# A change to a kernel

A Trainium2 kernel in Tile for eight cores. Each change is traced through the code before it is run; then its result is given, and at the end why.

## The inputs

From the reference program:

~~~python
kernel_name = 'mk_seq_preln_d1_jaxref_r8_f9361c'
~~~

The reference program's inputs, by name, type and shape, before any split over the cores:

~~~text
L0_attn_hidden_states: bfloat16 [4, 512, 512]
L0_attn_q_weight: bfloat16 [512, 512]
L0_attn_q_scale: bfloat16 [512]
L0_attn_k_weight: bfloat16 [128, 512]
L0_attn_k_scale: bfloat16 [128]
L0_attn_v_weight: bfloat16 [128, 512]
L0_attn_v_scale: bfloat16 [128]
L0_attn_o_weight: bfloat16 [512, 512]
L0_attn_o_scale: bfloat16 [512]
L0_ffn_w1: bfloat16 [1792, 512]
L0_ffn_mean_w1: bfloat16 [1792, 512]
L0_ffn_w2: bfloat16 [512, 1792]
L0_ffn_mean_w2: bfloat16 [512, 1792]
L0_ffn_w3: bfloat16 [1792, 512]
L0_ffn_mean_w3: bfloat16 [1792, 512]
~~~

## The kernel

This version passes the check below. Lines that stand in the diff are not repeated here, as marked.

~~~python
from contextlib import ExitStack
import concourse.bass as bass
from concourse import masks, mybir
AX = ("core_a", "core_b", "hbm")
G8 = [list(range(8))]
F32 = mybir.dt.float32
BF = mybir.dt.bfloat16
F16 = mybir.dt.float16
ALU = mybir.AluOpType
ACT = mybir.ActivationFunctionType
X = mybir.AxisListType.X
HID = 512
INTER = 1792
SHI = INTER // 8
MSC = 256.0
BIG = 1.0e30
def input_shard_spec():
    return {
        "L0_attn_hidden_states": (("core_a", "core_b"), None, None),
        "L0_attn_o_weight": (AX, None),
        "L0_attn_o_scale": (AX,),
        "L0_ffn_w1": (AX, None),
        "L0_ffn_mean_w1": (AX, None),
        "L0_ffn_w3": (AX, None),
        "L0_ffn_mean_w3": (AX, None),
        "L0_ffn_w2": (AX, None),
        "L0_ffn_mean_w2": (AX, None),
    }
def kernel(tc, ins, outs):
    nc = tc.nc
    out = outs[0]
    A = {k.replace("L0_attn_", "").replace("L0_ffn_", "f_"): v for k, v in ins.items()}
    ENG = mybir.EngineType
# ... lines 34 to 40 stand in the diff
        psv = es.enter_context(tc.psum_pool(name="psv", bufs=1))
        pss = es.enter_context(tc.psum_pool(name="pss", bufs=1))
        es.enter_context(tc.manual_schedule(engines={ENG.PE, ENG.Activation, ENG.DVE, ENG.Pool, ENG.SP}))
        x = A["hidden_states"]
        x_all = const.tile([128, 4, HID], BF, name="x_all")
# ... lines 46 to 61 stand in the diff
            nc.sync.dma_start(out=fw[:, w, :, :], in_=A["f_w" + nm][:, :].rearrange("(c p) f -> p c f", p=112))
            nc.sync.dma_start(out=fm[:, w, :, :], in_=A["f_mean_w" + nm][:, :].rearrange("(c p) f -> p c f", p=112))
        fw2 = const.tile([128, 896], BF, name="fw2")
# ... lines 65 to 70 stand in the diff
        wz = const.tile([128, 512], BF, name="wz")
# ... lines 72 to 98 stand in the diff
            nc.vector.bn_stats(out=st[:], in_=xt)
            return st
        def rstd2(sts, nm):
            n = len(sts)
            mv = wk2.tile([128, n, 2], F32, name="mv" + nm)
            for i, st in enumerate(sts):
                nc.vector.bn_aggr(out=mv[:, i, :], in_=st[:])
            ve = wk2.tile([128, n], F32, name="ve" + nm)
            nc.vector.tensor_scalar(out=ve[:], in0=mv[:, :, 1], scalar1=1e-5, scalar2=None, op0=ALU.add)
# ... lines 108 to 145 stand in the diff
                                    op0=ALU.subtract, op1=ALU.mult)
            return xn
        def xtrans(t, xn):
# ... lines 149 to 218 stand in the diff
        part = const.tile([128, 4], F32, name="part")
        nc.gpsimd.memset(part[:], 0.0)
# ... lines 221 to 227 stand in the diff
            def one(r, j):
                def f():
                    ps = psm.tile([128, 512], F32, name="mps", tag="mx")
                    nc.tensor.matmul(ps[:], lhsT=QT[32 * j:32 * j + 16, a, r, qt * 128:(qt + 1) * 128],
                                     rhs=KT[32 * j:32 * j + 16, a, :], start=True, stop=True)
                    nc.vector.tensor_reduce(out=mp[:, r, 32 * j + 16:32 * j + 17], in_=ps[:], axis=X, op=ALU.max,
                                            negate=True)
                return f
            return [one(r, j) for r in range(4) for j in range(4)]
        def T(qt, a):
            mp = mpads[qt * 2 + a]
            tq = pss.tile([128, 4, 128], BF, name="tq", tag="ms")
            for r in range(4):
                nc.tensor.transpose(tq[:, r, :], mp[:, r, :], idb[:])
            q2 = wk2.tile([128, 4, 128], F16, name="q2")
            nc.vector.scalar_tensor_tensor(out=q2[:], in0=tq[:], scalar=1.0 / MSC,
                                           in1=QT[:, a, :, qt * 128:(qt + 1) * 128], op0=ALU.mult, op1=ALU.add)
            Q2[qt, a] = q2
        attn, PT, PVt = {}, {}, {}
        def E(qt, a):
            def one(jp, kt):
                def f():
                    q2 = Q2[qt, a]
                    ps = psx.tile([128, 2, 512], F32, name="sps", tag="ex")
                    for jl in range(2):
                        j = 2 * jp + jl
                        nc.tensor.matmul(ps[:, jl, :], lhsT=KT[32 * j:32 * j + 17, a, kt * 128:(kt + 1) * 128],
                                         rhs=q2[32 * j:32 * j + 17, :, :], start=True, stop=True)
                    p = wkp.tile([128, 2, 4, 128], BF, name="p")
                    nc.scalar.activation(out=p[:], in_=ps[:].rearrange("p j (r q) -> p j r q", r=4), func=ACT.Exp)
# ... lines 258 to 274 stand in the diff
                attn[qt] = atn
            at, pv = attn[qt], PVt[qt, a]
            rec = wk2.tile([128, 16, 1], F32, name="rec")
# ... lines 278 to 363 stand in the diff
            tp = pss.tile([128, 4, 128], BF, name="atp", tag="ms")
            for k in range(4):
                nc.tensor.transpose(tp[:, k, :], at[:, k * 128:(k + 1) * 128], idb[:])
            atT = wk2.tile([128, 4, 128], BF, name="atT")
            nc.vector.tensor_copy(out=atT[:], in_=tp[:])
            HT[qt] = atT
        def tail_b(qt):
            atT = HT[qt]
            yp = pss.tile([128, 8, 64], F32, name="yp", tag="ms")
            for k in range(4):
                nc.tensor.matmul(yp[:], lhsT=atT[:, k, :], rhs=Wo[:, :, k, :], start=k == 0, stop=k == 3)
            x1 = wk2.tile([128, HID], F32, name="x1")
            nc.vector.tensor_tensor(out=x1[:], in0=yp[:].rearrange("p r h -> p (r h)"), in1=x_own[:, qt, :], op=ALU.add)
            X1[qt] = x1
            mv, rs = rstd2([stats(x1[:], "c")], "c")
            return mv, rs
        def tail_c(qt, mv, rs):
            h = wk2.tile([128, HID], BF, name="h")
            nc.vector.tensor_scalar(out=h[:], in0=X1[qt][:], scalar1=mv[:, 0, 0:1], scalar2=rs[:, 0:1],
                                    op0=ALU.subtract, op1=ALU.mult)
            tp = pss.tile([128, 4, 128], BF, name="htp", tag="ms")
            for k in range(4):
                nc.tensor.transpose(tp[:, k, :], h[:, k * 128:(k + 1) * 128], idb[:])
            hT = wk2.tile([128, 4, 128], BF, name="hT")
            nc.vector.tensor_copy(out=hT[:], in_=tp[:])
            HT[qt] = hT
            G = wk2.tile([128, 14, 128], BF, name="G")
            GG[qt] = G
        def ffn(qt, m):
            hT, G = HT[qt], GG[qt]
            ps = psm.tile([128, 2, 2, 128], F32, name="gu", tag="mx")
            for w in range(2):
                for ml in range(2):
                    it = 2 * m + ml
                    for k in range(4):
                        nc.tensor.matmul(ps[:, w, ml, :], lhsT=W13[:, w * 4 + k, it * 128:(it + 1) * 128],
                                         rhs=hT[:, k, :], start=k == 0, stop=k == 3)
            th = wk2.tile([128, 2, 128], BF, name="th")
            nc.scalar.activation(out=th[:], in_=ps[:, 0], func=ACT.Tanh, scale=0.5)
            sg = wk2.tile([128, 2, 128], F32, name="sgt")
            nc.vector.scalar_tensor_tensor(out=sg[:], in0=th[:], scalar=1.0, in1=ps[:, 0], op0=ALU.add, op1=ALU.mult)
            nc.vector.tensor_tensor(out=G[:, 2 * m:2 * m + 2, :], in0=sg[:], in1=ps[:, 1], op=ALU.mult)
        def fin(qt):
            G = GG[qt]
            fo = pss.tile([128, 8, 64], F32, name="fo", tag="ms")
            for it in range(14):
                nc.tensor.matmul(fo[:], lhsT=G[:, it, :], rhs=W2[:, :, it, :], start=it == 0, stop=it == 13)
            o = wk2.tile([128, HID], BF, name="o")
            nc.vector.tensor_tensor(out=o[:], in0=fo[:].rearrange("p r h -> p (r h)"), in1=X1[qt][:], op=ALU.add)
            oall = wk2.tile([128, 8, HID], BF, name="oall")
            with tc.collective(replica_groups=G8, shared_outs=[oall[:]], sems=1) as cc:
                (s0,) = cc.sems
                inc = cc.remote_dma_broadcast_einops(oall[:], o[:], remote_sem=s0, repeat="R p f -> S p R f")
                cc.wait_inc(s0, inc, acquire=[oall[:]])
            of = out[:, :, :].rearrange("b (hf q p) f -> q p (b hf) f", hf=2, p=128)
            nc.sync.dma_start(out=of[qt], in_=oall[:])
# ... lines 420 to 446 stand in the diff
        for i in range(8):
# ... lines 448 to 510 stand in the diff
        fin(1)
~~~

## The check

Each version is built for the chip and then run in the instruction-level simulator with its race detector on. The run must end, and the outputs must be finite and agree with the reference within bounds. A version can fail by a data race, a semaphore race, a deadlock, NaN or inf, wrong values, a read of memory that it has not written, or a refusal by the build. The simulator fills memory that was never written with NaN and refuses most reads of bytes that still belong to an earlier tile. Tile gives a tile its slot at its first write; tiles of one tag take their slots in the order in which the code first writes them, while other ready work may be reordered; a deadlock over slots is found when the kernel is built.

## Change 1, to the kernel above

~~~diff
--- before.py
+++ after.py
@@ -34,7 +34,6 @@
     with ExitStack() as es:
         const = es.enter_context(tc.sbuf_pool(name="const", bufs=1))
         wk2 = es.enter_context(tc.sbuf_pool(name="wk2", bufs=2))
-        wk4 = es.enter_context(tc.sbuf_pool(name="wk4", bufs=6))
         wkp = es.enter_context(tc.sbuf_pool(name="wkp", bufs=10))
         psx = es.enter_context(tc.psum_pool(name="psx", bufs=2))
         psm = es.enter_context(tc.psum_pool(name="psm", bufs=2))
@@ -46,16 +45,14 @@
         wn = const.tile([128, 6, HID], BF, name="wn")
         xv = x[0].rearrange("(t p) f -> p t f", p=128)
         qv = A["q_weight"][:, :].rearrange("(t p) f -> p t f", p=128)
+        scb = const.tile([128, 8], BF, name="scb")
         nc.sync.dma_start(out=x_all[:, 0:2, :], in_=xv[:, 0:2, :])
-        nc.sync.dma_start(out=wn[:, 4, :], in_=A["k_weight"][:, :])
+        nc.scalar.dma_start(out=wn[:, 4, :], in_=A["k_weight"][:, :])
         nc.sync.dma_start(out=x_all[:, 2:4, :], in_=xv[:, 2:4, :])
         nc.sync.dma_start(out=wn[:, 0:2, :], in_=qv[:, 0:2, :])
-        scb = const.tile([128, 8], BF, name="scb")
-        nc.sync.dma_start(out=scb[:, 4:5], in_=A["k_scale"][:].rearrange("(p o) -> p o", o=1))
+        nc.scalar.dma_start(out=scb[:, 4:5], in_=A["k_scale"][:].rearrange("(p o) -> p o", o=1))
         nc.sync.dma_start(out=scb[:, 0:4], in_=A["q_scale"][:].rearrange("(t p) -> p t", p=128))
         nc.sync.dma_start(out=wn[:, 2:4, :], in_=qv[:, 2:4, :])
-        nc.sync.dma_start(out=wn[:, 5, :], in_=A["v_weight"][:, :])
-        nc.sync.dma_start(out=scb[:, 5:6], in_=A["v_scale"][:].rearrange("(p o) -> p o", o=1))
         fw = const.tile([112, 2, 2, HID], BF, name="fw")
         fm = const.tile([112, 2, 2, HID], BF, name="fm")
         for w, nm in ((0, "1"), (1, "3")):
@@ -65,6 +62,8 @@
         fm2 = const.tile([128, 896], BF, name="fm2")
         nc.sync.dma_start(out=fw2[:], in_=A["f_w2"][:, :].rearrange("h (two f) -> (h two) f", two=2))
         nc.sync.dma_start(out=fm2[:], in_=A["f_mean_w2"][:, :].rearrange("h (two f) -> (h two) f", two=2))
+        nc.sync.dma_start(out=wn[:, 5, :], in_=A["v_weight"][:, :])
+        nc.sync.dma_start(out=scb[:, 5:6], in_=A["v_scale"][:].rearrange("(p o) -> p o", o=1))
         wo = const.tile([64, HID], BF, name="wo")
         nc.sync.dma_start(out=wo[:], in_=A["o_weight"][:, :])
         nc.sync.dma_start(out=scb[:64, 6:7], in_=A["o_scale"][:].rearrange("(p o) -> p o", o=1))
@@ -72,27 +71,36 @@
         nc.vector.memset(wz[:].bitcast(F32), 0.0)
         half = const.tile([128, 1], F32, name="half")
         nc.vector.memset(half[:], -0.5)
+        selq = const.tile([128, 2, 4, 4, 32], F32, name="selq")
+        nc.vector.memset(selq[:].rearrange("p t r j s -> p (t r j s)"), 0.0)
+        selk = const.tile([128, 8, 32], F32, name="selk")
+        nc.vector.memset(selk[:].rearrange("p g s -> p (g s)"), 0.0)
+        pid = nc.vector.partition_id()
         dume = const.tile([128, 1], F32, name="dume")
         nc.scalar.activation(out=dume[:], in_=half[:], func=ACT.Exp)
         id16 = const.tile([128, 128], F16, name="id16")
         masks.make_identity(nc, id16[:])
-        WqT = const.tile([128, 4, 2, 4, 4, 32], F16, name="WqT")
+        WqT = const.tile([128, 4, 4, 2, 4, 32], F16, name="WqT")
         WkT = const.tile([128, 4, 8, 32], F16, name="WkT")
         nc.gpsimd.memset(WkT[:].rearrange("p k g s -> p (k g) s")[:, :, 16:32].bitcast(F32), 0.0)
-        nc.gpsimd.memset(WqT[:].rearrange("p k a r j s -> p (k a r j) s")[:, :, 16:32].bitcast(F32), 0.0)
+        nc.gpsimd.memset(WqT[:].rearrange("p t k j r s -> p (t k j r) s")[:, :, 16:32].bitcast(F32), 0.0)
         idb = const.tile([128, 128], BF, name="idb")
         nc.vector.tensor_copy(out=idb[:], in_=id16[:])
         kb = const.tile([128, 1], F32, name="kb")
         idr = id16[:].rearrange("p (j s) -> p j s", s=32)
         nc.vector.tensor_reduce(out=kb[:], in_=idr[:, :, 16:17], axis=mybir.AxisListType.XY, op=ALU.add)
         nc.vector.tensor_scalar(out=kb[:], in0=kb[:], scalar1=MSC, scalar2=None, op0=ALU.mult)
-        for i in range(10):
+        nc.vector.tensor_copy(out=selk[:, :, 0:16], in_=id16[:].rearrange("p (g s) -> p g s", s=16))
+        for tp in range(2):
+            for jl in range(2):
+                nc.vector.tensor_copy(out=selq[:, tp, :, 2 * tp + jl, 0:16],
+                                      in_=id16[:, jl * 64:(jl + 1) * 64].rearrange("p (r s) -> p r s", s=16))
+        for i in range(6):
             wps = psx.tile([128, 512], F32, name="wps", tag="ex")
             nc.tensor.matmul(wps[:], lhsT=wz[:, 0:128], rhs=wz[:], start=True, stop=True)
         xnT = const.tile([128, 4, 512], F16, name="xnT")
         asum = const.tile([128, 8], F32, name="asum")
         cs = const.tile([128, 8], F32, name="cs")
-        sc32 = const.tile([128, 8], F32, name="sc32")
         WvT = const.tile([128, 4, 128], F16, name="WvT")
         def stats(xt, nm):
             st = wk2.tile([128, 6], F32, name="st" + nm)
@@ -108,38 +116,56 @@
             rs = wk2.tile([128, n], F32, name="rs" + nm)
             nc.gpsimd.tensor_tensor(out=rs[:], in0=ve[:], in1=half[:].to_broadcast([128, n]), op=ALU.pow)
             return mv, rs
-        sgs = {}
-        def wact(t):
+        def wabs(t):
             src, n = (wn[:, t, :], 128) if t < 6 else (wo[:], 64)
             junk = wk2.tile([128, HID], BF, name="junk")
             nc.scalar.activation(out=junk[:n], in_=src, func=ACT.Abs, accum_out=asum[:n, t:t + 1])
-            sg = wk4.tile([128, HID], BF, name="sg")
+        def wscale(lo, hi, n=128):
+            nc.vector.scalar_tensor_tensor(out=cs[:n, lo:hi], in0=asum[:n, lo:hi], scalar=HID * 1e-8,
+                                           in1=scb[:n, lo:hi], op0=ALU.max, op1=ALU.mult)
+        def wtrans(t):
+            tp = psx.tile([128, 4, 128], BF, name="wtp", tag="ex")
+            for k in range(4):
+                nc.tensor.transpose(tp[:, k, :], wn[:, t, k * 128:(k + 1) * 128], idb[:])
+            if t == 4:
+                dst = WkT[:].rearrange("p k g s -> p (k g) s")
+            else:
+                dst = WqT[:, t].rearrange("p k j r s -> p (k j r) s")
+            nc.scalar.activation(out=dst[:, :, 0:16], in_=tp[:].rearrange("p k (e s) -> p (k e) s", s=16), func=ACT.Sign)
+        def wsgn_t(t, dst, dt):
+            n = 128 if t < 6 else 64
+            src = wn[:, t, :] if t < 6 else wo[:]
+            sg = wk2.tile([128, HID], dt, name=f"sg{t}")
             nc.scalar.activation(out=sg[:n], in_=src, func=ACT.Sign)
-            sgs[t] = sg
-        wss = {}
-        def wmul(t):
-            n = 128 if t < 6 else 64
-            c = cs[:n, t:t + 1]
-            nc.vector.tensor_scalar(out=c, in0=asum[:n, t:t + 1], scalar1=HID * 1e-8, scalar2=sc32[:n, t:t + 1],
-                                    op0=ALU.max, op1=ALU.mult)
-            ws = wk2.tile([128, HID], BF if t >= 6 else F16, name=f"ws{int(t >= 6)}")
-            nc.vector.tensor_scalar(out=ws[:n], in0=sgs[t][:n], scalar1=c, scalar2=None, op0=ALU.mult)
-            wss[t] = ws
-        def wtrans(t):
-            ws = wss[t]
-            tp = psx.tile([128, 4, 128], F16, name="wtp", tag="ex")
-            for k in range(4):
-                nc.tensor.transpose(tp[:, k, :], ws[:, k * 128:(k + 1) * 128], id16[:])
-            if t == 4:
-                nc.vector.tensor_copy(out=WkT[:, :, :, 0:16], in_=tp[:].rearrange("p k (g d) -> p k g d", d=16))
-            elif t == 5:
-                nc.vector.tensor_copy(out=WvT[:], in_=tp[:])
-            else:
-                a, jj = t // 2, t % 2
-                for jl in range(2):
-                    nc.vector.tensor_copy(
-                        out=WqT[:, :, a, :, 2 * jj + jl, 0:16],
-                        in_=tp[:, :, jl * 64:(jl + 1) * 64].rearrange("p k (r d) -> p k r d", d=16))
+            wscale(t, t + 1, n)
+            D = wk2.tile([128, 128], dt, name=f"D{t}")
+            idt = idb if dt == BF else id16
+            nc.vector.tensor_scalar(out=D[:n, :n], in0=idt[:n, :n], scalar1=cs[:n, t:t + 1], scalar2=1.0 / HID,
+                                    op0=ALU.mult, op1=ALU.mult)
+            def rest(pool, tag):
+                tp = pool.tile([128, 4, n], F32, name=f"dtp{t}", tag=tag)
+                for k in range(4):
+                    nc.tensor.matmul(tp[:, k, :], lhsT=sg[:n, k * 128:(k + 1) * 128], rhs=D[:n, :n], start=True, stop=True)
+                nc.scalar.copy(out=dst[:], in_=tp[:])
+            return rest
+        cqk = const.tile([128, 2, 4], F32, name="cqk")
+        ckp = const.tile([128, 2], F32, name="ckp")
+        def kscale():
+            wscale(4, 5)
+            ps = psv.tile([128, 2], F32, name="ckps", tag="pv")
+            for a in range(2):
+                nc.tensor.matmul(ps[:, a:a + 1], lhsT=selk[:, 4 * a:4 * a + 4, :].rearrange("p g s -> p (g s)"),
+                                 rhs=cs[:, 4:5], start=True, stop=True)
+            nc.vector.tensor_copy(out=ckp[:], in_=ps[:])
+        def qscale(a):
+            wscale(2 * a, 2 * a + 2)
+            ps = psv.tile([128, 4], F32, name="cqps", tag="pv")
+            for r in range(4):
+                for tp in range(2):
+                    nc.tensor.matmul(ps[:, r:r + 1], lhsT=selq[:, tp, r].rearrange("p j s -> p (j s)"),
+                                     rhs=cs[:, 2 * a + tp:2 * a + tp + 1], start=tp == 0, stop=tp == 1)
+            nc.vector.tensor_scalar(out=cqk[:, a, :], in0=ps[:], scalar1=0.25 / (HID * HID), scalar2=ckp[:, a:a + 1],
+                                    op0=ALU.mult, op1=ALU.mult)
         def xnorm(t, mv, rs, i):
             xn = wk2.tile([128, HID], F16, name="xn")
             nc.vector.tensor_scalar(out=xn[:], in0=x_all[:, t, :], scalar1=mv[:, i, 0:1], scalar2=rs[:, i:i + 1],
@@ -149,70 +175,91 @@
             tp = psm.tile([128, 4, 128], F16, name="tp", tag="mx")
             for k in range(4):
                 nc.tensor.transpose(tp[:, k, :], xn[:, k * 128:(k + 1) * 128], id16[:])
-            nc.vector.tensor_copy(out=xnT[:, :, t * 128:(t + 1) * 128], in_=tp[:])
+            return tp
+        def xevac(t, tp, act):
+            dst = xnT[:, :, t * 128:(t + 1) * 128]
+            if act:
+                nc.scalar.copy(out=dst, in_=tp[:])
+            else:
+                nc.vector.tensor_copy(out=dst, in_=tp[:])
         KT = const.tile([128, 2, 512], F16, name="KT")
-        def kproj(a):
-            ps = psm.tile([128, 512], F32, name="kps", tag="mx")
+        def kproj(a, pool, tag):
+            ps = pool.tile([128, 512], F32, name="kps", tag=tag)
             for k in range(4):
                 nc.tensor.matmul(ps[:], lhsT=WkT[:, k, 4 * a:4 * a + 4, :].rearrange("p j s -> p (j s)"),
                                  rhs=xnT[:, k, :], start=k == 0, stop=k == 3)
             nc.scalar.activation(out=KT[:, a, :], in_=ps[:], func=ACT.Identity, bias=kb[:])
         QT = const.tile([128, 2, 4, 256], F16, name="QT")
         xo = const.tile([128, 4, 256], F16, name="xo")
-        def qproj(a, rp):
-            ps = psm.tile([128, 2, 256], F32, name="qps", tag="mx")
+        def qproj(a, rp, pool, tag):
+            ps = pool.tile([128, 2, 256], F32, name="qps", tag=tag)
             for rl in range(2):
                 r = 2 * rp + rl
                 for k in range(4):
-                    nc.tensor.matmul(ps[:, rl, :], lhsT=WqT[:, k, a, r, :, :].rearrange("p j s -> p (j s)"),
-                                     rhs=xo[:, k, :], start=k == 0, stop=k == 3)
-            nc.scalar.copy(out=QT[:, a, 2 * rp:2 * rp + 2, :], in_=ps[:])
+                    nc.tensor.matmul(ps[:, rl, :], lhsT=WqT[:, 2 * a:2 * a + 2, k, :, r, :], rhs=xo[:, k, :],
+                                     start=k == 0, stop=k == 3)
+            for rl in range(2):
+                r = 2 * rp + rl
+                nc.scalar.activation(out=QT[:, a, r, :], in_=ps[:, rl, :], func=ACT.Copy, scale=cqk[:, a, r:r + 1])
         V = const.tile([128, 4, 8, 17], BF, name="V")
-        def vproj():
-            ps = psv.tile([128, 4, 128], F32, name="vps", tag="pv")
+        def vproj(pool, tag):
+            ps = pool.tile([128, 4, 128], F32, name="vps", tag=tag)
             for t in range(4):
                 for k in range(4):
                     nc.tensor.matmul(ps[:, t, :], lhsT=xnT[:, k, t * 128:(t + 1) * 128], rhs=WvT[:, k, :],
                                      start=k == 0, stop=k == 3)
             nc.scalar.copy(out=V[:, :, :, 0:16], in_=ps[:].rearrange("p t (g d) -> p t g d", d=16))
-        wact(4)
+        wabs(4)
+        wtrans(4)
         s0 = stats(x_all[:, 0, :], "a")
         s1 = stats(x_all[:, 1, :], "b")
         mv0, rs0 = rstd2([s0, s1], "a")
-        nc.vector.tensor_scalar(out=sc32[:, 4:5], in0=scb[:, 4:5], scalar1=1.0 / HID, scalar2=None, op0=ALU.mult)
-        wmul(4)
         s2 = stats(x_all[:, 2, :], "a")
         s3 = stats(x_all[:, 3, :], "b")
         mv1, rs1 = rstd2([s2, s3], "a")
-        wact(0)
-        wact(1)
-        wtrans(4)
+        wabs(0)
+        wtrans(0)
+        wabs(1)
         xn0 = xnorm(0, mv0, rs0, 0)
         xn1 = xnorm(1, mv0, rs0, 1)
-        xtrans(0, xn0)
-        xtrans(1, xn1)
-        nc.vector.tensor_scalar(out=sc32[:, 0:4], in0=scb[:, 0:4], scalar1=0.25 / HID, scalar2=None, op0=ALU.mult)
+        tp0 = xtrans(0, xn0)
+        tp1 = xtrans(1, xn1)
+        xevac(0, tp0, False)
+        xevac(1, tp1, False)
+        wtrans(1)
         xn2 = xnorm(2, mv1, rs1, 0)
         xn3 = xnorm(3, mv1, rs1, 1)
-        xtrans(2, xn2)
-        xtrans(3, xn3)
-        pid = nc.vector.partition_id()
-        wmul(0)
-        wtrans(0)
+        tp2 = xtrans(2, xn2)
+        tp3 = xtrans(3, xn3)
+        xevac(2, tp2, True)
+        xevac(3, tp3, False)
+        kscale()
         nc.vector.tensor_copy(out=xo[:], in_=xnT[:, :, bass.ds((pid % 2) * 256, 256)])
-        kproj(0)
-        wmul(1)
-        wtrans(1)
-        qproj(0, 0)
-        qproj(0, 1)
-        kproj(1)
-        wact(2)
-        wact(3)
-        wact(5)
+        qscale(0)
+        kproj(0, psx, "ex")
+        qproj(0, 0, psm, "mx")
+        qproj(0, 1, psm, "mx")
+        W13 = const.tile([128, 8, INTER], BF, name="W13")
+        W2 = const.tile([128, 8, 14, 64], BF, name="W2")
+        Wo = const.tile([128, 8, 4, 64], BF, name="Wo")
+        sW13 = const.tile([128, 8, SHI], BF, name="sW13")
+        sW2 = const.tile([128, 14, 64], BF, name="sW2")
+        sWo = const.tile([128, 4, 64], BF, name="sWo")
+        every = const.tile([128, 8, 4], F32, name="every")
+        d = const.tile([112, 2, 2, HID], BF, name="d")
+        d2 = const.tile([128, 896], BF, name="d2")
+        co = const.tile([128, 4], F32, name="co")
+        sd = const.tile([112, 2, 2, HID], BF, name="sd")
+        sd2 = const.tile([128, 896], BF, name="sd2")
+        cI = const.tile([128, 3, 128], BF, name="cI")
+        flat = lambda ap: ap.rearrange("p c f -> p (c f)")
+        for w in range(2):
+            nc.gpsimd.tensor_tensor(out=d[:, w], in0=fw[:, w], in1=fm[:, w], op=ALU.subtract)
+        nc.gpsimd.tensor_tensor(out=d2[:], in0=fw2[:], in1=fm2[:], op=ALU.subtract)
         mpads = []
         for i in range(4):
             mp = const.tile([128, 4, 128], BF, name=f"mpad{i}")
-            nc.gpsimd.memset(mp[:].rearrange("p r s -> p (r s)").bitcast(F32), 0.0)
+            nc.vector.memset(mp[:].rearrange("p r s -> p (r s)").bitcast(F32), 0.0)
             mpads.append(mp)
         ones = const.tile([128, 128], F32, name="ones")
         nc.gpsimd.memset(ones[:], 1.0)
@@ -221,7 +268,59 @@
         nc.gpsimd.memset(V[:, :, :, 16:17], 1.0)
         pidg = nc.gpsimd.partition_id()
         x_own = const.tile([128, 2, HID], BF, name="x_own")
-        nc.gpsimd.tensor_copy(out=x_own[:], in_=x_all[:, bass.ds((pidg % 2) * 2, 2), :])
+        def fp_abs(w):
+            jf = wk2.tile([128, 1024], BF, name="junkf")
+            if w < 2:
+                nc.scalar.activation(out=jf[:112, :], in_=flat(d[:, w]), func=ACT.Abs, accum_out=part[:112, w:w + 1])
+            else:
+                nc.scalar.activation(out=jf[:, :896], in_=d2[:], func=ACT.Abs, accum_out=part[:, 2:3])
+        def fp_x():
+            with tc.collective(replica_groups=G8, shared_outs=[every[:]], sems=1) as cc:
+                (s0,) = cc.sems
+                inc = cc.remote_dma_broadcast_einops(every[:], part[:], remote_sem=s0, repeat="R p f -> S p R f")
+                cc.wait_inc(s0, inc, acquire=[every[:]])
+        def fp_sgn(w):
+            if w < 2:
+                nc.scalar.activation(out=flat(sd[:, w]), in_=flat(d[:, w]), func=ACT.Sign)
+            else:
+                nc.scalar.activation(out=sd2[:], in_=d2[:], func=ACT.Sign)
+        def fp_coef():
+            tot = const.tile([128, 4], F32, name="tot")
+            nc.vector.tensor_reduce(out=tot[:], in_=every[:].rearrange("p r f -> p f r"), axis=X, op=ALU.add)
+            cps = pss.tile([128, 4], F32, name="cps", tag="ms")
+            nc.tensor.matmul(cps[:], lhsT=ones[:], rhs=tot[:], start=True, stop=True)
+            nc.vector.tensor_scalar(out=co[:], in0=cps[:], scalar1=1.0 / (HID * INTER), scalar2=None, op0=ALU.mult)
+            for w in range(3):
+                nc.vector.tensor_scalar(out=cI[:, w, :], in0=idb[:], scalar1=co[:, w:w + 1], scalar2=None, op0=ALU.mult)
+        def fp_w(w, b):
+            tp = pss.tile([128, 2, SHI], F32, name="ftp", tag="ms")
+            for kl in range(2):
+                k = 2 * b + kl
+                for c in range(2):
+                    o = tp[:, kl, c * 112:(c + 1) * 112]
+                    nc.tensor.matmul(o, lhsT=fm[:, w, c, k * 128:(k + 1) * 128], rhs=idb[:112, :112], start=True, stop=False)
+                    nc.tensor.matmul(o, lhsT=sd[:, w, c, k * 128:(k + 1) * 128], rhs=cI[:112, w, :112], start=False, stop=True)
+            nc.scalar.copy(out=sW13[:, w * 4 + 2 * b:w * 4 + 2 * b + 2, :], in_=tp[:])
+        def fp_w2(lo, hi):
+            tp = pss.tile([128, hi - lo, 128], F32, name="ftp2", tag="ms")
+            for c in range(lo, hi):
+                nc.tensor.matmul(tp[:, c - lo, :], lhsT=fm2[:, c * 128:(c + 1) * 128], rhs=idb[:], start=True, stop=False)
+                nc.tensor.matmul(tp[:, c - lo, :], lhsT=sd2[:, c * 128:(c + 1) * 128], rhs=cI[:, 2, :], start=False, stop=True)
+            nc.scalar.activation(out=sW2[:].rearrange("p (two c) h -> p two c h", two=2)[:, :, lo:hi, :],
+                                 in_=tp[:].rearrange("p c (h two) -> p two c h", two=2), func=ACT.Copy, scale=0.5)
+        def fp_gather():
+            with tc.collective(replica_groups=G8, shared_outs=[W13[:], W2[:], Wo[:]], sems=3) as cc:
+                s0, s1, s2 = cc.sems
+                i2 = cc.remote_dma_broadcast_einops(Wo[:].rearrange("p r k h -> p r (k h)"),
+                                                    sWo[:].rearrange("p k h -> p (k h)"), remote_sem=s2,
+                                                    repeat="R p f -> S p R f")
+                i0 = cc.remote_dma_broadcast_einops(W13[:], sW13[:], remote_sem=s0, repeat="R p k i -> S p k (R i)")
+                i1 = cc.remote_dma_broadcast_einops(W2[:].rearrange("p r t h -> p r (t h)"),
+                                                    sW2[:].rearrange("p t h -> p (t h)"), remote_sem=s1,
+                                                    repeat="R p f -> S p R f")
+                cc.wait_inc(s2, i2, acquire=[Wo[:]])
+                cc.wait_inc(s0, i0, acquire=[W13[:]])
+                cc.wait_inc(s1, i1, acquire=[W2[:]])
         Q2 = {}
         def M(qt, a):
             mp = mpads[qt * 2 + a]
@@ -258,17 +357,16 @@
                     PT[qt, a, jp, kt] = p
                 return f
             return [one(jp, kt) for jp in range(2) for kt in range(4)]
-        def PV(qt, a, jp):
-            if jp == 0:
+        def PV(qt, a, j):
+            jp, jl = j // 2, j % 2
+            if j == 0:
                 pvn = psv.tile([128, 16, 17], F32, name="pv", tag="pv")
                 PVt[qt, a] = pvn
             pv = PVt[qt, a]
-            for jl in range(2):
-                j = 2 * jp + jl
-                for r in range(4):
-                    for kt in range(4):
-                        nc.tensor.matmul(pv[:, j * 4 + r, :], lhsT=PT[qt, a, jp, kt][:, jl, r, :],
-                                         rhs=V[:, kt, 4 * a + j, :], start=kt == 0, stop=kt == 3)
+            for r in range(4):
+                for kt in range(4):
+                    nc.tensor.matmul(pv[:, j * 4 + r, :], lhsT=PT[qt, a, jp, kt][:, jl, r, :],
+                                     rhs=V[:, kt, 4 * a + j, :], start=kt == 0, stop=kt == 3)
         def norm(qt, a):
             if qt not in attn:
                 atn = wk2.tile([128, HID], BF, name="attn")
@@ -278,86 +376,6 @@
             nc.vector.reciprocal(out=rec[:], in_=pv[:, :, 16:17])
             nc.vector.tensor_tensor(out=at[:, a * 256:(a + 1) * 256].rearrange("p (h d) -> p h d", d=16),
                                     in0=pv[:, :, 0:16], in1=rec[:].to_broadcast([128, 16, 16]), op=ALU.mult)
-        W13 = const.tile([128, 8, INTER], BF, name="W13")
-        W2 = const.tile([128, 8, 14, 64], BF, name="W2")
-        Wo = const.tile([128, 8, 4, 64], BF, name="Wo")
-        sW13 = const.tile([128, 8, SHI], BF, name="sW13")
-        sW2 = const.tile([128, 14, 64], BF, name="sW2")
-        sWo = const.tile([128, 4, 64], BF, name="sWo")
-        every = const.tile([128, 8, 4], F32, name="every")
-        d = const.tile([112, 2, 2, HID], BF, name="d")
-        d2 = const.tile([128, 896], BF, name="d2")
-        co = const.tile([128, 4], F32, name="co")
-        con = const.tile([128, 4], F32, name="con")
-        wf = d
-        wf2 = d2
-        u = const.tile([128, 3, 1024], F32, name="u")
-        flat = lambda ap: ap.rearrange("p c f -> p (c f)")
-        def fp_sub():
-            for w in range(2):
-                nc.gpsimd.tensor_tensor(out=d[:, w], in0=fw[:, w], in1=fm[:, w], op=ALU.subtract)
-            nc.gpsimd.tensor_tensor(out=d2[:], in0=fw2[:], in1=fm2[:], op=ALU.subtract)
-        def fp_abs():
-            for w in range(2):
-                jf = wk2.tile([128, 1024], BF, name="junkf")
-                nc.scalar.activation(out=jf[:112, :], in_=flat(d[:, w]), func=ACT.Abs, accum_out=part[:112, w:w + 1])
-            jf = wk2.tile([128, 1024], BF, name="junkf")
-            nc.scalar.activation(out=jf[:, :896], in_=d2[:], func=ACT.Abs, accum_out=part[:, 2:3])
-            with tc.collective(replica_groups=G8, shared_outs=[every[:]], sems=1) as cc:
-                (s0,) = cc.sems
-                inc = cc.remote_dma_broadcast_einops(every[:], part[:], remote_sem=s0, repeat="R p f -> S p R f")
-                cc.wait_inc(s0, inc, acquire=[every[:]])
-        def fp_coef():
-            tot = const.tile([128, 4], F32, name="tot")
-            nc.vector.tensor_reduce(out=tot[:], in_=every[:].rearrange("p r f -> p f r"), axis=X, op=ALU.add)
-            cps = pss.tile([128, 4], F32, name="cps", tag="ms")
-            nc.tensor.matmul(cps[:], lhsT=ones[:], rhs=tot[:], start=True, stop=True)
-            nc.vector.tensor_scalar(out=co[:], in0=cps[:], scalar1=1.0 / (HID * INTER), scalar2=None, op0=ALU.mult)
-            nc.vector.tensor_scalar(out=con[:], in0=co[:], scalar1=-1.0, scalar2=None, op0=ALU.mult)
-            for w in range(2):
-                nc.gpsimd.tensor_scalar(out=u[:112, w, :], in0=flat(d[:, w]), scalar1=BIG, scalar2=co[:112, w:w + 1],
-                                        op0=ALU.mult, op1=ALU.min)
-            nc.gpsimd.tensor_scalar(out=u[:, 2, :896], in0=d2[:], scalar1=BIG, scalar2=co[:, 2:3], op0=ALU.mult,
-                                    op1=ALU.min)
-        def fp_w(w):
-            nc.vector.scalar_tensor_tensor(out=flat(wf[:, w]), in0=u[:112, w, :], scalar=con[:112, w:w + 1],
-                                           in1=flat(fm[:, w]), op0=ALU.max, op1=ALU.add)
-            tp = pss.tile([128, 4, SHI], BF, name="ftp", tag="ms")
-            for k in range(4):
-                for c in range(2):
-                    nc.tensor.transpose(tp[:, k, c * 112:(c + 1) * 112], wf[:, w, c, k * 128:(k + 1) * 128],
-                                        idb[:112, :112])
-            nc.vector.tensor_copy(out=sW13[:, w * 4:(w + 1) * 4, :], in_=tp[:])
-        def fp_w2():
-            nc.vector.scalar_tensor_tensor(out=wf2[:], in0=u[:, 2, :896], scalar=con[:, 2:3], in1=fm2[:], op0=ALU.max,
-                                           op1=ALU.add)
-            tp = pss.tile([128, 7, 128], BF, name="ftp2", tag="ms")
-            for c in range(7):
-                nc.tensor.transpose(tp[:, c, :], wf2[:, c * 128:(c + 1) * 128], idb[:])
-            for two in range(2):
-                nc.vector.tensor_scalar(out=sW2[:, two * 7:(two + 1) * 7, :],
-                                        in0=tp[:].rearrange("p c (h two) -> p two c h", two=2)[:, two],
-                                        scalar1=0.5, scalar2=None, op0=ALU.mult)
-        def fp_o():
-            nc.vector.tensor_scalar(out=sc32[:64, 6:7], in0=scb[:64, 6:7], scalar1=1.0 / HID, scalar2=None, op0=ALU.mult)
-            wmul(6)
-            tp = pss.tile([128, 4, 64], BF, name="otp", tag="ms")
-            for k in range(4):
-                nc.tensor.transpose(tp[:, k, :], wss[6][:64, k * 128:(k + 1) * 128], idb[:64, :64])
-            nc.vector.tensor_copy(out=sWo[:], in_=tp[:])
-        def fp_gather():
-            with tc.collective(replica_groups=G8, shared_outs=[W13[:], W2[:], Wo[:]], sems=3) as cc:
-                s0, s1, s2 = cc.sems
-                i2 = cc.remote_dma_broadcast_einops(Wo[:].rearrange("p r k h -> p r (k h)"),
-                                                    sWo[:].rearrange("p k h -> p (k h)"), remote_sem=s2,
-                                                    repeat="R p f -> S p R f")
-                i0 = cc.remote_dma_broadcast_einops(W13[:], sW13[:], remote_sem=s0, repeat="R p k i -> S p k (R i)")
-                i1 = cc.remote_dma_broadcast_einops(W2[:].rearrange("p r t h -> p r (t h)"),
-                                                    sW2[:].rearrange("p t h -> p (t h)"), remote_sem=s1,
-                                                    repeat="R p f -> S p R f")
-                cc.wait_inc(s2, i2, acquire=[Wo[:]])
-                cc.wait_inc(s0, i0, acquire=[W13[:]])
-                cc.wait_inc(s1, i1, acquire=[W2[:]])
         X1, HT, GG = {}, {}, {}
         def tail_a(qt):
             at = attn[qt]
@@ -420,27 +438,38 @@
         units = [(0, 0), (0, 1), (1, 0), (1, 1)]
         Ms = [M(*un) for un in units]
         Es = [E(*un) for un in units]
-        fp_sub()
+        rest = {}
         for i, f in enumerate(Ms[0]):
             f()
+            if i == 0:
+                kproj(1, psx, "ex")
             if i == 1:
-                wmul(2)
                 wtrans(2)
+                wabs(2)
             if i == 3:
-                wmul(3)
                 wtrans(3)
-            if i == 6:
-                qproj(1, 0)
+                wabs(3)
+            if i == 5:
+                fp_abs(0)
+                qscale(1)
+            if i == 7:
+                qproj(1, 0, psx, "ex")
             if i == 8:
-                qproj(1, 1)
+                qproj(1, 1, psx, "ex")
+                fp_abs(1)
             if i == 9:
-                nc.vector.tensor_scalar(out=sc32[:, 5:6], in0=scb[:, 5:6], scalar1=1.0 / HID, scalar2=None, op0=ALU.mult)
-                wmul(5)
-                wtrans(5)
-            if i == 12:
-                vproj()
-                fp_abs()
-                wact(6)
+                fp_abs(2)
+                fp_x()
+                nc.gpsimd.tensor_copy(out=x_own[:], in_=x_all[:, bass.ds((pidg % 2) * 2, 2), :])
+            if i == 10:
+                wabs(5)
+                rest[5] = wsgn_t(5, WvT, F16)
+            if i == 13:
+                rest[5](psx, "ex")
+            if i == 15:
+                vproj(psx, "ex")
+                fp_sgn(0)
+                fp_sgn(1)
         Ms[1][0]()
         Ms[1][1]()
         T(0, 0)
@@ -448,63 +477,81 @@
             Es[0][i]()
             for f in Ms[1][2 + 2 * i:4 + 2 * i]:
                 f()
+            if i == 0:
+                fp_sgn(2)
             if i == 1:
                 fp_coef()
+                wabs(6)
+                rest[6] = wsgn_t(6, sWo, BF)
+            if i == 2:
+                rest[6](pss, "ms")
             if i == 3:
-                fp_o()
+                fp_w(0, 0)
             if i == 4:
-                fp_w(0)
+                fp_w(0, 1)
+                PV(0, 0, 0)
             if i == 5:
-                fp_w(1)
-                PV(0, 0, 0)
+                fp_w(1, 0)
+                PV(0, 0, 1)
             if i == 6:
-                fp_w2()
-                fp_gather()
+                fp_w(1, 1)
+            if i == 7:
+                fp_w2(0, 4)
+        fp_w2(4, 7)
+        fp_gather()
         Ms[2][0]()
         Ms[2][1]()
         T(0, 1)
         for i in range(8):
             Es[1][i]()
+            if i == 0:
+                PV(0, 0, 2)
             if i == 1:
-                PV(0, 0, 1)
+                PV(0, 0, 3)
                 norm(0, 0)
             for f in Ms[2][2 + 2 * i:4 + 2 * i]:
                 f()
-            if i == 5:
-                PV(0, 1, 0)
+            if i >= 5 and i < 7:
+                PV(0, 1, i - 5)
         Ms[3][0]()
         Ms[3][1]()
         T(1, 0)
         for i in range(8):
             Es[2][i]()
+            if i < 2:
+                PV(0, 1, 2 + i)
             if i == 1:
-                PV(0, 1, 1)
                 norm(0, 1)
             if i == 2:
                 tail_a(0)
             if i == 3:
                 mr = tail_b(0)
-            if i == 4:
+            if i == 5:
                 tail_c(0, *mr)
             for f in Ms[3][2 + 2 * i:4 + 2 * i]:
                 f()
-            if i == 5:
-                PV(1, 0, 0)
+            if i >= 5 and i < 7:
+                PV(1, 0, i - 5)
         T(1, 1)
         for i in range(8):
             Es[3][i]()
+            if i < 2:
+                PV(1, 0, 2 + i)
             if i == 1:
-                PV(1, 0, 1)
                 norm(1, 0)
-            if i < 7:
-                ffn(0, i)
-            if i == 5:
-                PV(1, 1, 0)
+            if i in (2, 3, 4, 5):
+                ffn(0, i - 2)
+            if i >= 5 and i < 7:
+                PV(1, 1, i - 5)
+        PV(1, 1, 2)
+        PV(1, 1, 3)
+        norm(1, 1)
+        ffn(0, 4)
+        tail_a(1)
+        ffn(0, 5)
+        mr = tail_b(1)
+        ffn(0, 6)
         fin(0)
-        PV(1, 1, 1)
-        norm(1, 1)
-        tail_a(1)
-        mr = tail_b(1)
         tail_c(1, *mr)
         for m in range(7):
             ffn(1, m)
~~~

### Trace

1. The hunks, in order.
- Pools: `wk4` goes.
- DMA: `k_weight` and `k_scale` move to `nc.scalar`; `scb` is allocated earlier; the v loads come after `fm2`.
- Constants: `selq`, `selk` added; `WqT` becomes [128,4,4,2,4,32]; warm-up trips drop from 10 to 6; `pid` moves up; `sc32` goes.
- Weights: `wact`/`wmul`/old `wtrans` become `wabs`, `wscale`, `wtrans`, `wsgn_t`, `kscale`, `qscale`; scales go through `cqps`, `ckps` (tag `pv`) into `cqk`, `ckp`.
- Projections: pool and tag become arguments; `xtrans` is split from `xevac`; the mpad memsets go to DVE and the `d` subtractions move earlier on Pool.
- FFN preparation: `u`, `con` replaced by `sd`, `sd2`, `cI`; `fp_w` halves, `fp_w2` in two ranges.
- `PV` works per j; the loops are reordered.

2. PSUM space. `sps` is 2·512·4 = 4096 B, so `ex` takes 2 slots of two banks; `mx` takes 2 banks, `pv` 1, `ms` 1: 8 in all. New tiles: `dtp` 4·128·4 = 2048 B; `ftp` 2·224·4 = 1792 B; `ftp2` at most 2048 B; `ckps`, `cqps` a few bytes. Each fits one bank. SBUF: `u` alone (12 KiB) and `wk4` (6 KiB) leave, while `selq` 4 KiB, `selk` 1 KiB, `sd` 4 KiB, `sd2` 1.75 KiB, `cI` 0.75 KiB and the sg/D pairs (about 5 KiB) arrive. Growth is small or negative.

3. New `WqT` layout. The transpose of q tile t gives columns e·16+s with e = 4·jl + r. The destination `WqT[:, t].rearrange("p k j r s -> p (k j r) s")`, sliced `[:, :, 0:16]`, is [128,32,16], and the source "p k (e s) -> p (k e) s" is also [128,32,16], so e maps to (j r). `qproj` reads `WqT[:, 2 * a:2 * a + 2, k, :, r, :]`, 2·2·32 = 128 columns in order (t, jl, s); the head is 2·tp + jl, the j of the old code. Columns 16..31 are zeroed by the Pool memset through the same tile. The operand now has three free dims, steps 1024, 128 and 1. The Trainium skill describes an operand as a start address plus step/count pairs in a 4-D layout, so the pattern fits. Whether the builder wants `lhsT` flat is not shown; `rhs=q2[32 * j:32 * j + 17, :, :]` shows only that the moving side may be multi-dimensional. A small doubt stays.

4. Are the scales put on the right rows? `selk[p, g, s]` is 1 at p = 16g+s, so `ckps` column a at partition 32j+s is cs[16(4a+j)+s, 4]. `selq[p, tp, r, 2tp+jl, s]` is 1 at p = 64jl+16r+s; the two matmuls sum disjoint j rows. Thus `cqk[32j+s, a, r]` = c_q·c_k·0.25/512². The old factors were 0.25/512 for q and 1/512 for k, so the product agrees. Rows s ≥ 16 get 0, so QT row 32j+16 is 0, and `q2` adds tq/256 there against KT's 256 from `kb`. KT is unscaled, of order tens, and safe in F16. Values agree.

5. Accumulation flags. In `qscale` each column r finishes its pair before the next `start=True` clears the bank's bits; in `fp_w` each `o` finishes both matmuls before the next. The Trainium skill says `first_mm` clears bits, not data, so finished columns survive.

6. First writers. `wscale(4,5)` needs asum column 4: `wabs(4)` comes first. `wscale(0,2)` follows `wabs(0)`, `wabs(1)`. `qscale(1)` at i=5 follows `wabs(2)` at i=1 and `wabs(3)` at i=3. Columns 5 and 6 each follow their own `wabs`. `scb` columns 0:6 and [:64, 6:7] are all loaded by DMA. `idb` is written before `wtrans(4)`. `cs` columns are written by `wscale` just before being read. Nothing unwritten is read.

7. FFN values. Old: fm plus d·BIG clipped to ±co, which is fm + sign(d)·co. New: `fm` through `idb`, plus `sd` through `cI[:112, w, :112]`, diag(co). `cI` is BF, so co is rounded by at most about 0.4%; the final weight was BF before as well. `part` rows 112..127 are zeroed by the Pool memset. `sW13` rows w·4+2b..+2 for four calls cover 0..7; `fp_w2(0,4)` and `(4,7)` cover c 0..6 in both halves, scale 0.5 kept. All precede `fp_gather`, as does `rest[6]` writing `sWo`. `fp_sgn(0)`, `(1)` run at i=15 and `(2)` at Es[0] i=0, before use.

8. `wsgn_t`: D = id·cs·(1/512), sg and D share a dtype; out[col, m] = sg[m, col]·D[m, m], the scaled transpose. For t=6, n=64 throughout and `sWo` is [128,4,64]. It matches the old `wmul` result.

9. Slot deadlock. `mx`: tp0, tp1, both evacuated, then tp2, tp3, both evacuated: two slots suffice. `ex`, `ms`: each new user is read out directly in its own call. `pv`: `ckps` and `cqps` are read at once; `qscale(1)` at i=5 of Ms[0] precedes the first `PV`; then PV(0,0,0..3), `norm(0,0)` at Es[1] i=1, and PV(0,1,0) only at i=5. The last group: PV(1,1,2), PV(1,1,3), norm.

10. `wkp`, 10 slots. Es[0] writes tiles 0..7; PV(0,0,0) at i=4 and PV(0,0,1) at i=5 finish with tiles 0..3. Es[1][0], [1] write tiles 8 and 9; Es[1][2] needs tile 0's slot, free. PV(0,0,3) at i=1 frees 4..7 before Es[1][6] needs tile 4's. Es[2][2] needs tile 8's slot, freed by PV(0,1,1) at Es[1] i=6. PV with j=2, 3 comes after all jp=1 tiles. No cycle.

11. Engine legality. The Pool subtractions use SBUF only; `x_own` stays Pool SBUF to SBUF and comes before `tail_b`. The PSUM evacuations are on ACT and DVE. `activation(... func=ACT.Copy, scale=cqk[:, a, r:r + 1])` takes a [128,1] pointer scale, which the Trainium skill allows for ACTIVATE. The ACT DMAs write bytes of `wn` and `scb` apart from the SP ones, and their readers are tracked tile accesses.

12. Tail. `ffn(0, 0..3)` at Es[3] i=2..5, then 4, 5, 6 around `tail_a(1)` and `tail_b(1)`; `HT[0]`, `GG[0]` and `X1[0]` are keyed by qt with two slots each, so the interleaving keeps them. `fin(0)` follows `ffn(0, 6)`.

13. Forecast: no fault followed to its end. The riskiest new access is the three-dim `lhsT` on `WqT`; the dst rearrange in `wtrans` settles its values, with slight doubt on the builder and on the BF `cI`.

Verdict before the run: it passes the check (chance of passing: 80 in 100).

### Result

The version was refused by the build.

~~~text
AssertionError: matmul: the stationary operand (lhsT) lowers to [[4096, 128], [1024, 2], [128, 2], [1, 32]], which must be a [K, M] pattern with exactly one free dimension (got 4 dims including the partition dim); slice or rearrange lhsT so its free dims merge (the compiler back end: "RHS AP can only have one free dimension")
~~~

## Trying a fix

Step 3 found this operand and left it as a small doubt. The message's `[1024, 2], [128, 2], [1, 32]` are its q-tile, jl and s dims in `WqT[:, 2 * a:2 * a + 2, k, :, r, :]`; 4096 is the row. The repair tried here stores them contiguously for fixed (a, k, r), since these steps cannot merge.

~~~diff
--- before.py
+++ after.py
@@ -81,8 +81,8 @@
         id16 = const.tile([128, 128], F16, name="id16")
         masks.make_identity(nc, id16[:])
-        WqT = const.tile([128, 4, 4, 2, 4, 32], F16, name="WqT")
+        WqT = const.tile([128, 2, 4, 4, 4, 32], F16, name="WqT")
         WkT = const.tile([128, 4, 8, 32], F16, name="WkT")
         nc.gpsimd.memset(WkT[:].rearrange("p k g s -> p (k g) s")[:, :, 16:32].bitcast(F32), 0.0)
-        nc.gpsimd.memset(WqT[:].rearrange("p t k j r s -> p (t k j r) s")[:, :, 16:32].bitcast(F32), 0.0)
+        nc.gpsimd.memset(WqT[:].rearrange("p a k r j s -> p (a k r j) s")[:, :, 16:32].bitcast(F32), 0.0)
         idb = const.tile([128, 128], BF, name="idb")
         nc.vector.tensor_copy(out=idb[:], in_=id16[:])
@@ -130,7 +130,12 @@
             if t == 4:
                 dst = WkT[:].rearrange("p k g s -> p (k g) s")
+                nc.scalar.activation(out=dst[:, :, 0:16], in_=tp[:].rearrange("p k (e s) -> p (k e) s", s=16),
+                                     func=ACT.Sign)
             else:
-                dst = WqT[:, t].rearrange("p k j r s -> p (k j r) s")
-            nc.scalar.activation(out=dst[:, :, 0:16], in_=tp[:].rearrange("p k (e s) -> p (k e) s", s=16), func=ACT.Sign)
+                a, jj = t // 2, t % 2
+                for jl in range(2):
+                    nc.scalar.activation(
+                        out=WqT[:, a, :, :, 2 * jj + jl, 0:16],
+                        in_=tp[:, :, jl * 64:(jl + 1) * 64].rearrange("p k (r s) -> p k r s", s=16), func=ACT.Sign)
         def wsgn_t(t, dst, dt):
             n = 128 if t < 6 else 64
@@ -197,5 +202,5 @@
                 r = 2 * rp + rl
                 for k in range(4):
-                    nc.tensor.matmul(ps[:, rl, :], lhsT=WqT[:, 2 * a:2 * a + 2, k, :, r, :], rhs=xo[:, k, :],
+                    nc.tensor.matmul(ps[:, rl, :], lhsT=WqT[:, a, k, r, :, :].rearrange("p j s -> p (j s)"), rhs=xo[:, k, :],
                                      start=k == 0, stop=k == 3)
             for rl in range(2):
~~~

For fixed a, k and r the four j blocks of 32 now lie together, so `lhsT` lowers to one free dimension of 128, in the head order that `selq` uses. The tile keeps 4096 elements per partition. The q evacuation becomes two Sign activations with at most three free dims, as the original copies had. The other printed `lhsT` operands already merge. A fault hidden behind the refusal remains possible, likeliest at the Copy activation with a pointer scale or in the values. Chance of passing: 77 in 100.

The patched version passed the check.

The run confirms that storing `WqT` as a, k, r, j, s satisfies the build and keeps the values within bounds; the patched version was not run on a chip. For the check, the patch cures the fault and adds no waits beyond what the data needs. The single Sign activation per q tile becomes two; the rest of the change stays. The check ran all hunks together.

## Why change 1 failed

The deciding rule comes from the build's message: the stationary operand of a matmul must be a [K, M] pattern with exactly one free dimension. Before the change, `qproj` kept to it by flattening `WqT[:, k, a, r, :, :]` with `"p j s -> p (j s)"`: the four heads of 32 columns lay side by side for fixed k, a and r, so the slice was one contiguous run.

On a chip. The build refuses this version, so no program exists and nothing reaches a chip.

The trace in hindsight. Step 3 reached the deciding line and closed it wrongly. It computed "steps 1024, 128 and 1" correctly, then wrote "so the pattern fits" from the general 4-D operand layout, assuming that the builder takes that layout for a stationary operand too. It noted that `rhs=q2[32 * j:32 * j + 17, :, :]` covers only the moving side, and left "a small doubt" that step 13 repeated without following it up.

The printed code gave a warning: the old `qproj` flattened its operand with `"p j s -> p (j s)"`, as `kproj` does for `WkT` and as the new code does for `selk` and `selq`. The other `lhsT` operands printed are slices whose free dims come down to one. That points to the limit without stating it. Step 11, on engine legality, did not visit this operand.

To carry over. When a change re-lays out a tile used as `lhsT`, write the steps of the slice and check that its free dims merge into one; a multi-dimensional `rhs` in the same kernel does not show that the stationary side may have several.
